# A change to a kernel

A Trainium2 kernel in raw Bass. Each change is traced through the code before it is run; then its result is given, and at the end why.

## The inputs

From the reference program:

~~~python
kernel_name = 'mk_conv_preact_d4_conv_nchw128_r2_915550'
~~~

The reference program's inputs, by name, type and shape:

~~~text
x: float32 [4, 64, 128, 128]
L0_conv_ln_w: float32 [64]
L0_conv_ln_b: float32 [64]
L0_conv_qkv_w: float32 [192, 64]
L0_conv_proj_w: float32 [64, 64]
L0_conv_proj_b: float32 [64]
L1_conv_w_experts: float32 [4, 64, 4, 3, 3]
L1_conv_conv_w: float32 [16, 64, 1, 1]
L1_conv_conv_b: float32 [16]
L1_conv_fc_w: float32 [256, 4096]
L1_conv_fc_b: float32 [256]
L2_conv_in_proj_w: float32 [64, 64]
L2_conv_conv2d_w: float32 [64, 1, 3, 3]
L2_conv_conv2d_b: float32 [64]
L2_conv_dw_w: float32 [64, 1, 3, 3]
L2_conv_dw_b: float32 [64]
L2_conv_dw_ln_g: float32 [64]
L2_conv_dw_ln_b: float32 [64]
L2_conv_off_w: float32 [8, 64]
L2_conv_off_b: float32 [8]
L2_conv_x_proj_w: float32 [10, 64]
L2_conv_dt_w: float32 [64, 8]
L2_conv_dt_b: float32 [64]
L2_conv_A_logs: float32 [64, 1]
L2_conv_Ds: float32 [64]
L2_conv_out_ln_g: float32 [64]
L2_conv_out_ln_b: float32 [64]
L2_conv_out_proj_w: float32 [64, 64]
L3_conv_w3: float32 [64, 64, 3, 3]
L3_conv_w1: float32 [64, 64]
L3_conv_b: float32 [64, 64]
~~~

## The kernel

This version passes the check below. Parts that the changes do not touch are left out, as marked.

~~~python
from contextlib import ExitStack
import concourse.bass as bass
from concourse import mybir
F32 = mybir.dt.float32
BF16 = mybir.dt.bfloat16
I32 = mybir.dt.int32
ALU = mybir.AluOpType
ACT = mybir.ActivationFunctionType
AX = mybir.AxisListType
BATCH, C, H, W = 4, 64, 128, 128
P = 2 * C
PAIRS = BATCH // 2
PIX = H * W
ROWS = 4
CH = ROWS * W
NT = H // ROWS
# ... lines 17 to 19 left out
HEADS, HD = 8, 8
# ... lines 21 to 23 left out
EXPERTS, RED, FC = 4, 16, 256
DT_RANK = 8
PW = W + 2
BASE = 5
XBASE = 1
PROWS = H + BASE + 1
GN_EPS, LN_EPS = 1e-5, 1e-6
MAXR = 128
TAPS = [(dy, dx) for dy in (-1, 0, 1) for dx in (-1, 0, 1)]
NTAP = len(TAPS)
# ... lines 34 to 39 stand in the diff
for _name, _n in (("ln_w", 1), ("ln_b", 1), ("proj_b", 1), ("conv2d_b", 1), ("dw_b", 1), ("dw_ln_g", 1),
                  ("dw_ln_b", 1), ("dt_b", 1), ("A_logs", 1), ("Ds", 1), ("out_ln_g", 1), ("out_ln_b", 1),
                  ("fc_b", EXPERTS), ("conv2d_w", 9), ("dw_w", 9), ("experts", EXPERTS * 36), ("l3_b", C)):
# ... lines 43 to 60 left out
CREDIT = 2
def after(t):
    return t + 1 + CREDIT
def reuse(t):
    return t - 1 + CREDIT
def program(nc, x, vec, mat, dts, rows, fc, sel, far_sel, cst, out):
    ctx = ExitStack()
    with ctx:
        def sb(name, shape, dt=F32):
            return ctx.enter_context(nc.sbuf_tensor(name, shape, dt))
        def sem(name):
            return ctx.enter_context(nc.semaphore(name))
        X = sb("X", [P, H, W])
        PAD = sb("PAD", [P, PROWS, PW])
        VECS = sb("VECS", [P, NVEC])
        DTS = sb("DTS", [DT_RANK, 3 * C])
        ROWV = sb("ROWV", [P, 2 * RED + 4 * 16])
        CSTS = sb("CSTS", [P, NCST])
        WQ, WK, WV, WPROJ, WIN, WZ, WB, WC = (sb(n, [P, P]) for n in
            ("WQ", "WK", "WV", "WPROJ", "WIN", "WZ", "WB", "WC"))
# ... lines 81 to 88 stand in the diff
        SM = sb("SM", [P, 64])
        OUTB = sb("OUTB", [P, 1])
        SELB = sb("SELB", [WROWS, NTAP, P], BF16)
        FSEL = sb("FSEL", [ROWS * SG, ROWS, P])
        IDB = sb("IDB", [P, P], BF16)
        RI = sb("RI", [P, 1], I32)
# ... lines 95 to 98 left out
        def cs(name):
            a, n = CST[name]
            return CSTS[:, a:a + n]
        def vc(name, j=0, n=1):
            a = VEC[name][0] + j
            return VECS[:, a:a + n]
        def mt(name, lo=0, hi=P):
            a, n = MAT[name]
            return MATS[lo:hi, a:a + n]
        ident = cs("ident")
        PSUM = ctx.enter_context(nc.psum_tensor("PSUM", [P, 8, 512], F32))
        class Region:
            def __init__(self):
                self.at = 0
            def take(self, *shape):
                n = 1
                for d in shape:
                    n *= d
                a = REG[:, self.at:self.at + n]
                self.at += n
                assert self.at <= NREG, self.at
                if len(shape) == 2:
                    a = a.rearrange("p (a b) -> p a b", a=shape[0])
                if len(shape) == 3:
                    a = a.rearrange("p (a b c) -> p a b c", a=shape[0], b=shape[1])
                if len(shape) == 4:
                    a = a.rearrange("p (a b c d) -> p a b c d", a=shape[0], b=shape[1], c=shape[2])
# ... lines 126 to 131 stand in the diff
        SFAS = r.take(2, TW * TW)
        STB = r.take(TW, 2, TW)
        both = r.at
# ... lines 135 to 145 left out
        MHS = r.take(2, 6)
# ... lines 147 to 160 left out
        r = Region()
        OFF = r.take(H, 16)
# ... lines 163 to 169 stand in the diff
        HT = r.take(3, 64)
        W9 = r.take(ROWS, 2 * HALF, SG)
        WPART = r.take(ROWS, WROWS).bitcast(BF16).rearrange("p y (h n) -> p y h n", h=2)
        WTB = r.take(2, CH).bitcast(BF16)
        PRD = r.take(2, CH)
        FAR = r.take(3, ROWS * SG)
# ... lines 176 to 183 left out
        load = sem("load")
        const_ready = sem("const_ready")
        settled = sem("settled")
        const_pe = sem("const_pe")
        const_act = sem("const_act")
        const_dve = sem("const_dve")
        x_in = [sem(f"x_in{j}") for j in range(4)]
        stats_done = sem("stats_done")
        gn_dve, gn_pe, gn_act = sem("gn_dve"), sem("gn_pe"), sem("gn_act")
        names = {}
        def steps(*ns):
# ... lines 195 to 202 stand in the diff
        tok_dve, tok_zero = sem("tok_dve"), sem("tok_zero")
        sf_dve = sem("sf_dve")
        mha_pe, mha_act = sem("mha_pe"), sem("mha_act")
        mh_qm, mh_s, mh_mx, mh_nmx, mh_exp, mh_rec, mh_pn, mh_pt, mh_ptc, mh_vm, mh_pv = steps(
            "mh_qm", "mh_s", "mh_mx", "mh_nmx", "mh_exp", "mh_rec", "mh_pn", "mh_pt", "mh_ptc", "mh_vm", "mh_pv")
        so_dve, so_pe, so_act, so_zero = sem("so_dve"), sem("so_pe"), sem("so_act"), sem("so_zero")
        o_e, o_tr, o_at, o_mm, o_x = steps("o_e", "o_tr", "o_at", "o_mm", "o_x")
        fc_in = sem("fc_in")
        l1_xn, l1_mm, l1_x = steps("l1_xn", "l1_mm", "l1_x")
# ... lines 212 to 218 stand in the diff
        far_step, far_w, far_tr, far_wt, far_b = (sem(n) for n in ("far_step", "far_w", "far_tr", "far_wt", "far_b"))
        rad_dve, rad_pe = sem("rad_dve"), sem("rad_pe")
        (df_zero, df_ht, df_abs, df_hat, df_w9, df_hi, df_r1, df_mid, df_lo, df_tr, df_wt, df_w, df_p, df_acc, df_xs,
         df_add) = (sem(n) for n in ("df_zero", "df_ht", "df_abs", "df_hat", "df_w9", "df_hi", "df_r1", "df_mid", "df_lo",
                                     "df_tr", "df_wt", "df_w", "df_p", "df_acc", "df_xs", "df_add"))
        far_xs = sem("far_xs")
        (sc_z, sc_bc, sc_abs, sc_exp, sc_ln, sc_delta, sc_u, sc_da, sc_bx, sc_h, sc_hc, sc_y, sc_cen, sc_sq, sc_var,
         sc_lv, sc_rs, sc_t, sc_x) = (sem(n) for n in (
            "sc_z", "sc_bc", "sc_abs", "sc_exp", "sc_ln", "sc_delta", "sc_u", "sc_da", "sc_bx", "sc_h", "sc_hc",
            "sc_y", "sc_cen", "sc_sq", "sc_var", "sc_lv", "sc_rs", "sc_t", "sc_x"))
        l3_xn, l3_mm, l3_o = steps("l3_xn", "l3_mm", "l3_o")
        out_dma = [sem(f"out_dma{k}") for k in range(2)]
        def settle(eng):
            eng.sem_inc(settled, 1)
# ... lines 233 to 235 left out
        def credit(eng, *sems):
            for s in sems:
                eng.sem_inc(s, CREDIT)
        block = ctx.enter_context(nc.Block())
        def xch(t):
            return X[:, bass.ds(t * ROWS, ROWS), :]
        def pch(t, base=BASE, dy=0, dx=0):
# ... lines 243 to 248 stand in the diff
            for lo in (0, C):
                sp.dma_start(VECS[lo:lo + C, :], vec).then_inc(load, 16)
                sp.dma_start(MATS[lo:lo + C, :], mat).then_inc(load, 16)
            sp.dma_start(DTS[:, :], dts).then_inc(load, 16)
            sp.dma_start(ROWV[:, :], rows).then_inc(load, 16)
# ... lines 254 to 258 left out
            with sp.Fori(0, PAIRS) as pair:
                sp.wait_ge(l3_o, pair * NT + CREDIT)
                for j in range(4):
                    sp.dma_start(X[:, j * H // 4:(j + 1) * H // 4, :],
                                 x[bass.ds(pair * P, P), j * H // 4:(j + 1) * H // 4, :]).then_inc(x_in[j], 16)
                sp.wait_ge(o_x, pair * NS + NS + CREDIT)
# ... lines 265 to 273 left out
        def expand(dve, k, st):
            a = AFF[:, bass.ds(st, 1), :, :].rearrange("p o (j s) (r c) -> p (o j) s r c", s=2, r=3)
            for b in range(2):
                for s in range(2):
                    first = EXPD[b * 64:b * 64 + 64, k, 0, s * C + b:s * C + b + 1]
# ... lines 279 to 330 left out
        def far_pe(pe, t, reach):
            with pe.Fori(0, reach * 2 + 1) as _:
                with pe.Fori(0, reach * 2 + ROWS) as d:
                    ys = pe.snap(t * ROWS + d - reach)
                    with pe.If(ys >= 0):
                        with pe.If(ys < H):
# ... lines 337 to 339 left out
                            pe.transpose(PSUM[0:ROWS * SG, ACC, 0:P], FAR[:, 2, :], ident).then_inc(far_tr, 1)
                            pe.wait_ge(far_wt, turn)
                            for y in range(ROWS):
                                ins = pe.matmul(PSUM[:, ZB, y * W:(y + 1) * W], FSEL[:, y, :],
                                                FWT[0:ROWS * SG, :], start=True, stop=True)
                            ins.then_inc(far_b, 1)
            pe.reg_add(far_pe_done, far_pe_done, 1)
# ... lines 347 to 360 stand in the diff
            return T * n + (m + 1 + CREDIT)
        PE_SUMS, POOL_SUMS = PE_TAPS, NTAP - 1 - PE_TAPS
        def product_buffer(q):
            return (q if q < PE_TAPS else q - 1) % 2
        assert (NTAP - 1) % 2 == 0
        def sample_and_scan_dve(dve, pair, stats):
# ... lines 367 to 369 left out
            def step(c, k, on):
                T = pair * NT + c
                def product(q):
                    if not on(0):
                        return
                    dy, dx = TAPS[q]
                    dve.wait_ge(df_w, turn(T, q))
                    if q == PE_TAPS:
                        dve.wait_ge(sc_y, reuse(T))
# ... lines 379 to 430 left out
        def sample_and_scan_pool(pool, pair):
# ... lines 432 to 439 left out
            def step(c, k, on):
                T = pair * NT + c
                if on(-2):
                    pool.wait_ge(sc_ln, after(T - 2))
                    pool.tensor_tensor(RL, RL, AB, ALU.add).then_inc(sc_delta, 1)
                    pool.wait_ge(sc_delta, after(T - 2))
                    pool.wait_ge(sc_y, after(T - 3))
                    pool.tensor_tensor(UU, RL, XS[:, k, :], ALU.mult).then_inc(sc_u, 1)
                if on(1):
                    pool.wait_ge(df_hat, after(T + 1))
                    pool.wait_ge(df_lo, after(T))
                    for j in range(3):
                        ins = pool.tensor_tensor(
                            W9[:, :, 3 * j:3 * j + 3, :].rearrange("p y d g -> p d y g"),
                            ht[:, j, :, 1, :].unsqueeze(1).broadcast_to([P, 3, ROWS, SG]), ht[:, :, :, 0, :], ALU.mult)
                    ins.then_inc(df_w9, 1)
                if on(2):
                    pool.wait_ge(df_w9, after(T + 1))
                    pool.tensor_tensor(HT, offs[:, bass.ds((c + 2) * 64, 64)].unsqueeze(1).broadcast_to([P, 3, 64]),
                                       cs("shift").unsqueeze(2).broadcast_to([P, 3, 64]), ALU.subtract).then_inc(df_ht, 1)
                if on(1):
                    pool.wait_ge(df_hi, after(T + 1))
                    pool.tensor_tensor(w9h, w9h, part(0), ALU.subtract).then_inc(df_r1, 1)
                    pool.wait_ge(df_mid, after(T + 1))
                    pool.tensor_tensor(part(2), w9h, part(1), ALU.subtract).then_inc(df_lo, 1)
                if on(0):
                    for m in range(POOL_SUMS):
                        q = PE_TAPS + 1 + m
                        pool.wait_ge(df_p, turn(T, q))
                        if m == 0:
                            pool.wait_ge(df_xs, after(T))
                        else:
                            pool.wait_ge(df_add, summed(T, m - 1, POOL_SUMS))
                        pool.tensor_tensor(XS[:, k, :], XS[:, k, :], PRD[:, product_buffer(q), :], ALU.add).then_inc(df_add, 1)
            pipeline(pool, step)
        def sample_and_scan_act(act, pair):
# ... lines 476 to 478 left out
            def step(c, k, on):
                T = pair * NT + c
                if on(-3):
                    act.wait_ge(sc_cen, after(T - 3))
                    act.wait_ge(sc_x, after(T - 4))
                    act.activation(RS2, PSUM[:, MB, :], ACT.Square).then_inc(sc_sq, 1)
                if on(-2):
                    act.wait_ge(sc_delta, after(T - 2))
                    act.wait_ge(sc_h, after(T - 3))
                    act.activation(DA, RL, ACT.Exp, scale=SM[:, 9:10]).then_inc(sc_da, 1)
                if on(-1):
                    act.wait_ge(sc_z, after(T - 1))
                    act.activation(AB, PSUM[:, ZB, :], ACT.Abs, bias=vc("dt_b")).then_inc(sc_abs, 1)
                    act.wait_ge(sc_u, after(T - 2))
                    act.wait_ge(sc_da, after(T - 2))
                    act.activation(RL, PSUM[:, ZB, :], ACT.Relu, bias=vc("dt_b"))
                    act.wait_ge(sc_abs, after(T - 1))
                    act.activation(AB, AB, ACT.Exp, scale=-1.0).then_inc(sc_exp, 1)
                if on(1):
                    act.wait_ge(df_w9, after(T + 1))
                    act.wait_ge(df_tr, after(T))
                    act.activation(part(0), w9h, ACT.Copy).then_inc(df_hi, 1)
                if on(2):
                    act.wait_ge(df_ht, after(T + 2))
                    act.activation(HT, HT, ACT.Abs).then_inc(df_abs, 1)
                    act.wait_ge(df_abs, after(T + 2))
                    act.activation(HT, HT, ACT.Relu, bias=1.0, scale=-1.0).then_inc(df_hat, 1)
                if on(1):
                    act.wait_ge(df_r1, after(T + 1))
                    act.activation(part(1), w9h, ACT.Copy).then_inc(df_mid, 1)
                if on(-1):
                    act.wait_ge(sc_exp, after(T - 1))
                    act.activation(AB, AB, ACT.Ln, bias=1.0).then_inc(sc_ln, 1)
                if on(-3):
                    act.wait_ge(sc_var, after(T - 3))
                    act.activation(RS2, PSUM[:, MB, :], ACT.Ln, bias=GNE[:, 1:2]).then_inc(sc_lv, 1)
                    act.wait_ge(sc_lv, after(T - 3))
                    act.activation(RS2, RS2, ACT.Exp, scale=-0.5).then_inc(sc_rs, 1)
                if on(1):
                    act.wait_ge(df_tr, after(T + 1))
                    act.activation(WTB[0:WROWS, (k + 1) % 2, :], TB, ACT.Copy).then_inc(df_wt, 1)
            pipeline(act, step)
        def sample_and_scan_pe(pe, pair):
            settle(pe)
            reach = pe.value_load(RI[0:1, 0:1], min_val=0, max_val=MAXR)
            def step(c, k, on):
# ... lines 525 to 565 left out
                if on(1):
                    pe.wait_ge(df_lo, after(T + 1))
# ... lines 568 to 573 left out
                if on(-2):
                    pe.wait_ge(sc_y, after(T - 2))
                    pe.wait_ge(sc_lv, after(T - 3))
                    pe.matmul(PSUM[:, MB, :], cs("center"), YY, start=True, stop=True)
# ... lines 578 to 586 stand in the diff
            dve.reg_mov(far_dve_turn, 0)
            dve.wait_ge(load, 16 * 9)
            for w in (WQ, WK, WV, WPROJ, WIN, WOUT, WZ, WB, WC):
# ... lines 590 to 599 left out
            dve.tensor_scalar(NOT3[:, :], cs("mask3"), -1.0, 1.0, ALU.mult, ALU.add).then_inc(const_dve, 1)
            dve.wait_ge(const_dve, 2)
            for s in range(2):
# ... lines 603 to 606 left out
                dve.tensor_copy(WCONV[p:q, s, :], mt("conv", p, q))
# ... lines 608 to 610 left out
                dve.tensor_scalar(WOUT[p:q, p:q], mt("out_proj", p, q), vc("out_ln_g")[p:q], None, ALU.mult)
                dve.tensor_tensor(WL3[p:q, :, p:q], mt("w3", p, q).rearrange("p (t o) -> p t o", t=9),
                                  cs("mask3")[p:q, p:q].unsqueeze(1).broadcast_to([C, 9, C]), ALU.mult)
                dve.tensor_tensor(NOT3[p:q, p:q], mt("w1", p, q), NOT3[p:q, p:q], ALU.mult).then_inc(const_dve, 1)
            dve.wait_ge(const_dve, 4)
# ... lines 616 to 624 stand in the diff
                p, q = s * C, s * C + C
                dve.tensor_copy(WZ[p:q, p:q], PSUM[p:q, 0, 0:C])
            dve.tensor_copy(OUTB[:, :], PSUM[:, 1, 0:1])
            dve.tensor_copy(WOUT2[:, :], PSUM[:, 2, 0:P])
            dve.wait_ge(const_act, 1)
            dve.tensor_scalar(SM[:, 9:10], SM[:, 10:11], -1.0, None, ALU.mult).then_inc(const_ready, 1)
            def group_norm(n):
                dve.wait_ge(stats_done, (n + 1) * NT)
                settle(dve)
                dve.bn_aggr(SM[:, 0:2], STATS[:, :, :]).then_inc(gn_dve, 1)
                dve.wait_ge(gn_pe, n * 2 + 1)
                dve.wait_ge(gn_dve, n * 5 + 1)
                dve.tensor_tensor(SM[:, 2:3], SM[:, 0:1], PSUM[:, 7, 0:1], ALU.subtract).then_inc(gn_dve, 1)
                dve.wait_ge(gn_dve, n * 5 + 2)
                dve.scalar_tensor_tensor(out=SM[:, 3:4], in0=SM[:, 2:3], scalar=SM[:, 2:3], in1=SM[:, 1:2],
                                         op0=ALU.mult, op1=ALU.add).then_inc(gn_dve, 1)
                dve.wait_ge(gn_act, n + 1)
                dve.reciprocal(SM[:, 5:6], SM[:, 6:7]).then_inc(gn_dve, 1)
                dve.wait_ge(gn_dve, n * 5 + 4)
                dve.scalar_tensor_tensor(out=SM[:, 4:5], in0=PSUM[:, 7, 0:1], scalar=-1.0, in1=SM[:, 5:6],
                                         op0=ALU.mult, op1=ALU.mult).then_inc(gn_dve, 1)
            def stats(t, s):
                dve.bn_stats(STATS[:, bass.ds(s, 1), :], xch(t)).then_inc(stats_done, 1)
            with dve.Fori(0, PAIRS) as pair:
                for j in range(4):
                    dve.wait_ge(x_in[j], pair * 16 + 16)
                    settle(dve)
# ... lines 652 to 664 stand in the diff
                dve.memset(EXPD, 0.0).then_inc(tok_zero, 1)
                dve.wait_ge(tok_zero, pair + 1)
                settle(dve)
                for s in range(2):
                    with dve.Fori(0, NS) as i:
                        p, q = s * C, s * C + C
                        dve.tensor_reduce(
                            STB[p:q, bass.ds(i + 1, 1), s, 1:1 + NS],
                            PAD[p:q, bass.ds(i * 8 + BASE, 8), 1:1 + W].rearrange("p r (b q) -> p b r q", q=8),
                            AX.XY, ALU.add).then_inc(tok_dve, 1)
# ... lines 675 to 830 left out
                with dve.Fori(0, NT // 2) as i:
                    for k in range(2):
# ... lines 833 to 835 left out
                        dve.tensor_tensor(xch(t), img(PSUM[:, k, :]), xch(t), ALU.add).then_inc(l1_x, 1)
# ... lines 837 to 841 left out
                with dve.Fori(0, NT // 2) as i:
                    for k in range(2):
# ... lines 844 to 864 stand in the diff
                dve.tensor_reduce(SM[0:1, 17:18], PSUM[0:1, 0, 0:P], AX.X, ALU.max).then_inc(rad_dve, 1)
                dve.wait_ge(rad_pe, pair * 2 + 2)
                dve.tensor_scalar(SM[:, 18:19], PSUM[:, 0, P:P + 1], 1.0, None, ALU.is_gt)
                dve.tensor_scalar(SM[:, 19:20], PSUM[:, 0, P:P + 1], MAXR - 1.0, 1.0, ALU.min, ALU.add).then_inc(rad_dve, 1)
                dve.wait_ge(rad_dve, pair * 5 + 3)
                dve.tensor_tensor(RI[:, :], SM[:, 18:19], SM[:, 19:20], ALU.mult).then_inc(rad_dve, 1)
# ... lines 871 to 876 left out
                with dve.Fori(0, NT // 2) as i:
                    for k in range(2):
# ... lines 879 to 881 left out
                        dve.wait_ge(out_dma[k], (pair * (NT // 2) + i + 1) * 16)
                        dve.scalar_tensor_tensor(out=img(OBUF[:, k, :]), in0=img(PSUM[:, k, :]), scalar=SM[:, 8:9],
# ... lines 884 to 900 stand in the diff
                sample_and_scan_pool(pool, pair)
                pool.wait_ge(sc_x, (pair + 1) * NT + CREDIT)
                settle(pool)
# ... lines 904 to 911 stand in the diff
            act.activation(SM[:, 10:11], vc("A_logs"), ACT.Exp).then_inc(const_act, 1)
            def group_norm(n):
                act.wait_ge(gn_pe, n * 2 + 2)
                act.activation(SM[:, 6:7], PSUM[:, 7, 1:2], ACT.Sqrt, bias=GNE[:, 0:1]).then_inc(gn_act, 1)
                act.wait_ge(gn_dve, n * 5 + 5)
            def normed(t, o, s):
                act.activation(o, xch(t), ACT.Identity, bias=NM, scale=RSTD).then_inc(s, 1)
            with act.Fori(0, PAIRS) as pair:
                group_norm(pair * 4)
# ... lines 921 to 936 stand in the diff
                act.wait_ge(ln0_yb, (pair + 1) * NT + CREDIT)
                settle(act)
                with act.Fori(0, NS // 2) as i:
                    S = [pair * NS + i * 2 + k for k in range(2)]
                    st = [i * 2 + k for k in range(2)]
                    for k in range(2):
                        act.wait_ge(sp_tr, reuse(S[k]))
                        act.activation(STG[:, k, :].rearrange("p (b r q) -> p b r q", b=NS, r=8),
                                       PAD[:, bass.ds(st[k] * 8 + BASE, 8), 1:1 + W].rearrange("p r (b q) -> p b r q", q=8),
                                       ACT.Identity).then_inc(sp_stage, 1)
                    for k in range(2):
                        act.wait_ge(sp_tr, after(S[k]))
                        act.wait_ge(sp_fold, reuse(S[k]))
                        act.activation(PIXT[:, k, :].rearrange("p (a b) -> p a b", a=2),
                                       PSUM[:, 2 + 2 * k:4 + 2 * k, :], ACT.Copy).then_inc(sp_pixt, 1)
                    for k in range(2):
                        act.wait_ge(sp_sub, after(S[k]))
                        act.activation(LG[:, k, :, :], LG[:, k, :, :], ACT.Exp, scale=C ** -0.5 / 64).then_inc(sp_exp, 1)
# ... lines 955 to 958 left out
                with act.Fori(0, NH // 2) as i:
                    N = [pair * NH + i * 2 + k for k in range(2)]
                    for k in range(2):
                        act.wait_ge(mh_nmx, after(N[k]))
                        act.wait_ge(mh_pt, reuse(N[k]))
                        for h in range(2):
                            ins = act.activation(PB[:, k, h, :], PSUM[:, 2 + k, h * TOK:(h + 1) * TOK], ACT.Exp,
                                                 bias=MHS[:, k, 2 + h:3 + h], scale=HD ** -0.5,
# ... lines 967 to 977 left out
                with act.Fori(0, NS // 2) as i:
                    S = [pair * NS + i * 2 + k for k in range(2)]
                    for k in range(2):
                        act.wait_ge(o_tr, after(S[k]))
                        act.wait_ge(o_mm, reuse(S[k]))
                        act.activation(WST[:, k, :].unsqueeze(1), STT[:, bass.ds(i * 2 + k, 1), :], ACT.Identity)
                        act.activation(ATB[:, k, :].rearrange("p (a b) -> p a b", a=2),
                                       PSUM[:, 2 * k:2 * k + 2, :], ACT.Copy).then_inc(o_at, 1)
# ... lines 986 to 991 left out
                with act.Fori(0, NT // 2) as i:
                    for k in range(2):
                        t = i * 2 + k
                        act.wait_ge(in_mm, reuse(pair * NT + t))
                        normed(t, img(i_xn[:, k, :]), in_xn)
# ... lines 997 to 1024 stand in the diff
                settle(act)
                with act.Fori(0, NT) as t:
                    normed(t, pch(t), l3_xn)
        @block.tensor
        def _(pe):
# ... lines 1030 to 1037 left out
            pe.matmul(PSUM[:, 1, 0:1], PLAIN[:, :], vc("out_ln_b"), start=True, stop=True)
            pe.matmul(PSUM[:, 2, 0:P], cs("center"), WOUT[:, :], start=True, stop=True).then_inc(const_pe, 1)
            pe.wait_ge(const_ready, 1)
            def group_norm(n):
                pe.wait_ge(gn_dve, n * 5 + 1)
# ... lines 1043 to 1064 stand in the diff
                    S = [pair * NS + i * 2 + k for k in range(2)]
                    for k in range(2):
                        pe.wait_ge(sp_stage, after(S[k]))
                        pe.wait_ge(sp_log, reuse(S[k]))
# ... lines 1069 to 1073 left out
                        pe.wait_ge(sp_pixt, reuse(S[k]))
# ... lines 1075 to 1078 left out
                    for k in range(2):
                        pe.wait_ge(sp_e, after(S[k]))
                        pe.wait_ge(sp_pixt, after(S[k]))
                        pe.wait_ge(sp_acc, reuse(S[k]))
# ... lines 1083 to 1170 left out
                with pe.Fori(0, NT // 2) as i:
                    for k in range(2):
                        t = i * 2 + k
                        pe.wait_ge(l1_x, reuse(pair * NT + t))
                        conv(k, WL1, t).then_inc(l1_mm, 1)
                group_norm(pair * 4 + 2)
                with pe.Fori(0, NT // 2) as i:
                    for k in range(2):
                        T = pair * NT + i * 2 + k
                        pe.wait_ge(in_xn, after(T))
                        pe.wait_ge(in_cp, reuse(T))
                        pe.matmul(PSUM[:, k, :], WIN[:, :], i_xn[:, k, :], start=True, stop=True).then_inc(in_mm, 1)
                pe.wait_ge(in_cp, (pair + 1) * NT + CREDIT)
                settle(pe)
# ... lines 1185 to 1214 stand in the diff
                pe.matmul(PSUM[:, 0, P:P + 1], cs("one")[0:1, :], SM[0:1, 17:18], start=True, stop=True).then_inc(rad_pe, 1)
                pe.wait_ge(rad_dve, pair * 5 + 5)
                sample_and_scan_pe(pe, pair)
                group_norm(pair * 4 + 3)
                pe.wait_ge(l3_xn, (pair + 1) * NT + CREDIT)
                settle(pe)
                with pe.Fori(0, NT // 2) as i:
                    for k in range(2):
                        t = i * 2 + k
                        pe.wait_ge(l3_o, reuse(pair * NT + t))
                        conv(k, WL3, t).then_inc(l3_mm, 1)
# ... lines 1226 to 1293 left out
~~~

## The check

Each version is built for the chip and then run in the instruction-level simulator with its race detector on. The run must end, and the outputs must be finite and agree with the reference within bounds. A version can fail by a data race, a semaphore race, a deadlock, NaN or inf, wrong values, a read of memory that it has not written, or a refusal by the build. The simulator fills memory that was never written with NaN and refuses most reads of bytes that still belong to an earlier tile.

## Change 1, to the kernel above

~~~diff
--- before.py
+++ after.py
@@ -34,6 +34,7 @@
 HALF = 5
 PARTS = 3
 WROWS = PARTS * HALF * SG
+DW1_VECTOR, DW2_VECTOR = 4, 5
 PE_TAPS = 4
 VEC = {}
 _at = 0
@@ -81,8 +82,8 @@
         WOUT2, GNE = sb("WOUT2", [P, P]), sb("GNE", [P, 2])
         WOFF = sb("WOFF", [P, 2, 2, GROUP])
         WCONV = sb("WCONV", [P, 2, RED])
-        WDW1 = sb("WDW1", [P, 9, P])
-        WDW2 = sb("WDW2", [P, 9, P])
+        WDW1 = sb("WDW1", [P, NTAP - DW1_VECTOR, P])
+        WDW2 = sb("WDW2", [P, NTAP - DW2_VECTOR, P])
         WL3 = sb("WL3", [P, 9, P])
         WL1 = sb("WL1", [P, 9, P])
         STATS = sb("STATS", [P, NT, 6])
@@ -126,6 +127,7 @@
                 return a
         r = Region()
         n_xn, n_sq, n_rs, n_y = (r.take(2, CH) for _ in range(4))
+        n_cen = r.take(2, 2, CH)
         r = Region()
         AFF = r.take(NS, NS, 9)
         EXPD = r.take(2, 8, 2 * C)
@@ -163,7 +165,7 @@
         l2at = r.at
         i_xn = r.take(2, CH)
         r.at = l2at
-        d_xb, d_sq, d_rs, d_y = (r.take(2, CH) for _ in range(4))
+        d_acc, d_xb, d_sq, d_rs, d_y = (r.take(2, CH) for _ in range(5))
         r.at = l2at
         MXR = r.take(P)
         r.at = l2at
@@ -195,8 +197,8 @@
             for n in ns:
                 names[n] = sem(n)
             return [names[n] for n in ns]
-        ln0_xn, ln0_cen, ln0_sq, ln0_var, ln0_ln, ln0_rs, ln0_y, ln0_yb = steps(
-            "ln0_xn", "ln0_cen", "ln0_sq", "ln0_var", "ln0_ln", "ln0_rs", "ln0_y", "ln0_yb")
+        ln0_xn, ln0_cen, ln0_cc, ln0_sq, ln0_var, ln0_ln, ln0_rs, ln0_y, ln0_yb = steps(
+            "ln0_xn", "ln0_cen", "ln0_cc", "ln0_sq", "ln0_var", "ln0_ln", "ln0_rs", "ln0_y", "ln0_yb")
         (sp_stage, sp_lgt, sp_tr, sp_pixt, sp_log, sp_mx, sp_sub, sp_exp, sp_sum, sp_rec, sp_aff, sp_e, sp_fold,
          sp_acc) = steps("sp_stage", "sp_lgt", "sp_tr", "sp_pixt", "sp_log", "sp_mx", "sp_sub", "sp_exp", "sp_sum",
                          "sp_rec", "sp_aff", "sp_e", "sp_fold", "sp_acc")
@@ -212,7 +214,8 @@
         l1_pool = sem("l1_pool")
         rt_pe, rt_dve, rt_act = sem("rt_pe"), sem("rt_dve"), sem("rt_act")
         in_xn, in_mm, in_cp = steps("in_xn", "in_mm", "in_cp")
-        d1_mm, d1_act = steps("d1_mm", "d1_act")
+        d1_mm, d1_sum, d1_act = steps("d1_mm", "d1_sum", "d1_act")
+        d1_tap, d2_tap = ([sem(f"{n}{k}") for k in range(2)] for n in ("d1_tap", "d2_tap"))
         border = sem("border")
         d2_mm, d2_xb, d2_cen, d2_sq, d2_var, d2_ln, d2_rs, d2_y, d2_g, d2_off, d2_o = steps(
             "d2_mm", "d2_xb", "d2_cen", "d2_sq", "d2_var", "d2_ln", "d2_rs", "d2_y", "d2_g", "d2_off", "d2_o")
@@ -243,6 +246,17 @@
             return PAD[:, bass.ds(t * ROWS + (base + dy), ROWS), 1 + dx:1 + dx + W]
         def img(a):
             return a.rearrange("p (r w) -> p r w", r=ROWS)
+        def in_turn(eng, n, ahead, behind, step):
+            lo = behind + behind % 2
+            hi = n - ahead - (n - ahead) % 2
+            def peeled(first, last):
+                for i in range(first, last):
+                    step(i, i % 2, lambda d: 0 <= i + d < n)
+            peeled(-ahead, lo)
+            with eng.Fori(lo // 2, hi // 2) as j:
+                for b in range(2):
+                    step(j * 2 + b, b, lambda d: True)
+            peeled(hi, n + behind)
         NM, RSTD = SM[:, 4:5], SM[:, 5:6]
         @block.sync
         def _(sp):
@@ -347,14 +361,7 @@
             pe.wait_ge(far_xs, pe.snap(far_pe_done, min_val=1))
             settle(pe)
         def pipeline(eng, step):
-            def peeled(first, last):
-                for c in range(first, last):
-                    step(c, c % 2, lambda d: 0 <= c + d < NT)
-            peeled(-2, 4)
-            with eng.Fori(2, NT // 2 - 1) as i:
-                for k in range(2):
-                    step(i * 2 + k, k, lambda d: True)
-            peeled(NT - 2, NT + 3)
+            in_turn(eng, NT, 2, 3, step)
         def turn(T, q):
             return T * NTAP + (q + 1 + CREDIT)
         def summed(T, m, n):
@@ -578,9 +585,20 @@
                     pe.wait_ge(sc_t, after(T - 3))
                     pe.matmul(PSUM[:, OB2, :], WOUT2[:, :], YY, start=True, stop=True).then_inc(sc_cen, 1)
             pipeline(pe, step)
+        def taps_done(i, j, n):
+            return i * n + (j + 1 + CREDIT)
+        def vector_tap(dve, i, t, j, n, acc, base, weights, done):
+            dy, dx = TAPS[j]
+            if j == 0:
+                ins = dve.tensor_scalar(img(acc), pch(t, base, dy, dx), vc(weights, 0), None, ALU.mult)
+            else:
+                dve.wait_ge(done, taps_done(i, j - 1, n))
+                ins = dve.scalar_tensor_tensor(out=img(acc), in0=pch(t, base, dy, dx), scalar=vc(weights, j), in1=img(acc),
+                                               op0=ALU.mult, op1=ALU.add)
+            ins.then_inc(done, 1)
         @block.vector
         def _(dve):
-            credit(dve, ln0_y, sp_log, sp_mx, sp_sub, sp_sum, sp_rec, sp_aff, sp_e, sp_acc, mh_qm, mh_mx, mh_nmx,
+            credit(dve, ln0_xn, ln0_cc, ln0_y, *d1_tap, d1_sum, *d2_tap, d2_xb, sp_log, sp_mx, sp_sub, sp_sum, sp_rec, sp_aff, sp_e, sp_acc, mh_qm, mh_mx, mh_nmx,
                    mh_rec, mh_pn, mh_vm, o_e, o_x, l1_x, in_cp, d2_y, d2_o, l3_o)
             credit(dve, df_p, df_xs, sc_bx, sc_h, sc_hc, sc_y, sc_t, sc_x)
             dve.reg_mov(far_dve_step, 0)
@@ -616,9 +634,9 @@
             for s in range(2):
                 p, q = s * C, s * C + C
                 dve.tensor_tensor(WL3[p:q, 4, p:q], WL3[p:q, 4, p:q], NOT3[p:q, p:q], ALU.add)
-            for w, name in ((WDW1, "conv2d_w"), (WDW2, "dw_w")):
-                for j in range(9):
-                    dve.tensor_scalar(w[:, j, :], ident, vc(name, j), None, ALU.mult)
+            for w, name, first in ((WDW1, "conv2d_w", DW1_VECTOR), (WDW2, "dw_w", DW2_VECTOR)):
+                for j in range(first, NTAP):
+                    dve.tensor_scalar(w[:, j - first, :], ident, vc(name, j), None, ALU.mult)
             dve.tensor_reduce(SM[:, 8:9], vc("l3_b", 0, C), AX.X, ALU.add).then_inc(const_dve, 1)
             dve.wait_ge(const_pe, 1)
             for s in range(2):
@@ -652,13 +670,26 @@
                     with dve.Fori(j * NT // 4, (j + 1) * NT // 4) as t:
                         dve.bn_stats(STATS[:, bass.ds(t, 1), :], xch(t)).then_inc(stats_done, 1)
                 group_norm(pair * 4)
-                with dve.Fori(0, NT // 2) as i:
-                    for k in range(2):
-                        T = pair * NT + i * 2 + k
-                        dve.wait_ge(ln0_rs, after(T))
-                        dve.wait_ge(ln0_yb, reuse(T))
-                        dve.scalar_tensor_tensor(out=n_y[:, k, :], in0=PSUM[:, k, :], scalar=vc("ln_w"),
-                                                 in1=n_rs[:, k, :], op0=ALU.mult, op1=ALU.mult).then_inc(ln0_y, 1)
+                dve.wait_ge(gn_dve, pair * 20 + 5)
+                settle(dve)
+                def step(i, b, there):
+                    T = [pair * NT + i * 2 + k for k in range(2)]
+                    if there(-2):
+                        for k in range(2):
+                            dve.wait_ge(ln0_rs, after(T[k] - 4))
+                            dve.wait_ge(ln0_yb, reuse(T[k] - 4))
+                            dve.scalar_tensor_tensor(out=n_y[:, k, :], in0=n_cen[:, b, k, :], scalar=vc("ln_w"),
+                                                     in1=n_rs[:, k, :], op0=ALU.mult, op1=ALU.mult).then_inc(ln0_y, 1)
+                    if there(0):
+                        for k in range(2):
+                            dve.wait_ge(ln0_cen, reuse(T[k]))
+                            dve.tensor_scalar(img(n_xn[:, k, :]), xch(i * 2 + k), RSTD, NM, ALU.mult,
+                                              ALU.add).then_inc(ln0_xn, 1)
+                    if there(-1):
+                        for k in range(2):
+                            dve.wait_ge(ln0_cen, after(T[k] - 2))
+                            dve.tensor_scalar(n_cen[:, 1 - b, k, :], PSUM[:, k, :], 1.0, None, ALU.mult).then_inc(ln0_cc, 1)
+                in_turn(dve, NT // 2, 0, 2, step)
                 dve.wait_ge(ln0_yb, (pair + 1) * NT + CREDIT)
                 dve.memset(STB, 0.0)
                 dve.memset(SFAS, 0.0)
@@ -844,21 +875,55 @@
                         t = i * 2 + k
                         dve.wait_ge(in_mm, after(pair * NT + t))
                         dve.tensor_scalar(pch(t), img(PSUM[:, k, :]), 1.0, None, ALU.mult).then_inc(in_cp, 1)
+                dve.wait_ge(in_cp, (pair + 1) * NT + CREDIT)
+                settle(dve)
                 with dve.Fori(0, NT // 2) as i:
-                    for k in range(2):
-                        t = i * 2 + k
-                        T = pair * NT + t
-                        dve.wait_ge(d2_rs, after(T))
-                        dve.wait_ge(d2_off, reuse(T))
-                        dve.scalar_tensor_tensor(out=d_y[:, k, :], in0=PSUM[:, 2 + k, :], scalar=vc("dw_ln_g"),
-                                                 in1=d_rs[:, k, :], op0=ALU.mult, op1=ALU.mult).then_inc(d2_y, 1)
-                    for k in range(2):
-                        t = i * 2 + k
-                        dve.wait_ge(d2_off, after(pair * NT + t))
-                        dve.tensor_tensor(OFF[:, bass.ds(t * ROWS, ROWS), :],
-                                          PSUM[:, 6 + k, 0:64].rearrange("p (a b) -> p a b", a=ROWS),
-                                          ROWV[:, 2 * RED:].rearrange("p (a b) -> p a b", a=ROWS),
-                                          ALU.add).then_inc(d2_o, 1)
+                    T = [pair * NT + i * 2 + k for k in range(2)]
+                    for j in range(DW1_VECTOR):
+                        for k in range(2):
+                            if j == 0:
+                                dve.wait_ge(d1_act, reuse(T[k]))
+                            vector_tap(dve, pair * (NT // 2) + i, i * 2 + k, j, DW1_VECTOR, d_acc[:, k, :], BASE,
+                                       "conv2d_w", d1_tap[k])
+                    for k in range(2):
+                        dve.wait_ge(d1_mm, after(T[k]))
+                        dve.wait_ge(d1_tap[k], taps_done(pair * (NT // 2) + i, DW1_VECTOR - 1, DW1_VECTOR))
+                        dve.tensor_tensor(d_acc[:, k, :], PSUM[:, k, :], d_acc[:, k, :], ALU.add).then_inc(d1_sum, 1)
+                dve.wait_ge(border, pair * 2 + 2)
+                settle(dve)
+                def step(i, b, there):
+                    T = [pair * NT + i * 2 + k for k in range(2)]
+                    def taps(first, last):
+                        if there(0):
+                            for j in range(first, last):
+                                for k in range(2):
+                                    if j == 0:
+                                        dve.wait_ge(d2_xb, reuse(T[k]))
+                                    vector_tap(dve, pair * (NT // 2) + i, i * 2 + k, j, DW2_VECTOR, d_acc[:, k, :], XBASE,
+                                               "dw_w", d2_tap[k])
+                    taps(0, DW2_VECTOR // 2)
+                    if there(-2):
+                        for k in range(2):
+                            dve.wait_ge(d2_rs, after(T[k] - 4))
+                            dve.wait_ge(d2_off, reuse(T[k] - 4))
+                            dve.scalar_tensor_tensor(out=d_y[:, k, :], in0=PSUM[:, 2 + k, :], scalar=vc("dw_ln_g"),
+                                                     in1=d_rs[:, k, :], op0=ALU.mult, op1=ALU.mult).then_inc(d2_y, 1)
+                    taps(DW2_VECTOR // 2, DW2_VECTOR)
+                    if there(0):
+                        for k in range(2):
+                            dve.wait_ge(d2_mm, after(T[k]))
+                            dve.wait_ge(d2_tap[k], taps_done(pair * (NT // 2) + i, DW2_VECTOR - 1, DW2_VECTOR))
+                            dve.wait_ge(d2_cen, reuse(T[k]))
+                            dve.scalar_tensor_tensor(out=d_xb[:, k, :], in0=PSUM[:, k, :], scalar=vc("dw_b"),
+                                                     in1=d_acc[:, k, :], op0=ALU.add, op1=ALU.add).then_inc(d2_xb, 1)
+                    if there(-3):
+                        for k in range(2):
+                            dve.wait_ge(d2_off, after(T[k] - 6))
+                            dve.tensor_tensor(OFF[:, bass.ds((i * 2 + k - 6) * ROWS, ROWS), :],
+                                              PSUM[:, 6 + k, 0:64].rearrange("p (a b) -> p a b", a=ROWS),
+                                              ROWV[:, 2 * RED:].rearrange("p (a b) -> p a b", a=ROWS),
+                                              ALU.add).then_inc(d2_o, 1)
+                in_turn(dve, NT // 2, 0, 3, step)
                 dve.wait_ge(d2_o, (pair + 1) * NT + CREDIT)
                 dve.tensor_reduce(SM[:, 16:17], OFF, AX.XY, ALU.max, apply_absolute_value=True).then_inc(rad_dve, 1)
                 dve.wait_ge(rad_pe, pair * 2 + 1)
@@ -884,17 +949,25 @@
                                                  in1=xch(t), op0=ALU.add, op1=ALU.add).then_inc(l3_o, 1)
         @block.gpsimd
         def _(pool):
-            credit(pool, ln0_yb, df_ht, df_w9, df_r1, df_lo, df_add, sc_delta, sc_u)
+            credit(pool, ln0_yb, ln0_sq, df_ht, df_w9, df_r1, df_lo, df_add, sc_delta, sc_u)
             pool.memset(PAD[:, :, :], 0.0).then_inc(border, 1)
             with pool.Fori(0, PAIRS) as pair:
-                with pool.Fori(0, NT // 2) as i:
-                    for k in range(2):
-                        t = i * 2 + k
-                        pool.wait_ge(ln0_y, after(pair * NT + t))
-                        if k == 0:
-                            pool.wait_ge(border, pair * 2 + 1)
-                        pool.tensor_tensor(pch(t), img(n_y[:, k, :]),
-                                           vc("ln_b").unsqueeze(2).broadcast_to([P, ROWS, W]), ALU.add).then_inc(ln0_yb, 1)
+                def step(i, b, there):
+                    T = [pair * NT + i * 2 + k for k in range(2)]
+                    if there(-1):
+                        for k in range(2):
+                            pool.wait_ge(ln0_cc, after(T[k] - 2))
+                            pool.wait_ge(ln0_var, reuse(T[k] - 2))
+                            v = n_cen[:, 1 - b, k, :]
+                            pool.tensor_tensor(n_sq[:, k, :], v, v, ALU.mult).then_inc(ln0_sq, 1)
+                    if there(-2):
+                        for k in range(2):
+                            pool.wait_ge(ln0_y, after(T[k] - 4))
+                            pool.tensor_tensor(pch(i * 2 + k - 4), img(n_y[:, k, :]),
+                                               vc("ln_b").unsqueeze(2).broadcast_to([P, ROWS, W]), ALU.add).then_inc(ln0_yb, 1)
+                pool.wait_ge(border, pair * 2 + 1)
+                settle(pool)
+                in_turn(pool, NT // 2, 0, 2, step)
                 pool.wait_ge(d1_act, (pair + 1) * NT + CREDIT)
                 settle(pool)
                 pool.memset(PAD[:, XBASE + H:XBASE + H + 1, :], 0.0).then_inc(border, 1)
@@ -904,8 +977,8 @@
                 pool.memset(PAD[:, BASE - 1:BASE, :], 0.0).then_inc(border, 1)
         @block.scalar
         def _(act):
-            credit(act, ln0_xn, ln0_sq, ln0_ln, ln0_rs, sp_stage, sp_pixt, sp_exp, mh_exp, mh_ptc, o_at, l1_xn, in_xn,
-                   d1_act, d2_xb, d2_sq, d2_ln, d2_rs, d2_g, l3_xn)
+            credit(act, ln0_ln, ln0_rs, sp_stage, sp_pixt, sp_exp, mh_exp, mh_ptc, o_at, l1_xn, in_xn,
+                   d1_act, d2_sq, d2_ln, d2_rs, d2_g, l3_xn)
             credit(act, df_abs, df_hat, df_hi, df_mid, df_wt, sc_abs, sc_exp, sc_ln, sc_da, sc_sq, sc_lv, sc_rs)
             act.wait_ge(load, 16 * 9)
             act.wait_ge(const_dve, 5)
@@ -921,16 +994,9 @@
                 with act.Fori(0, NT // 2) as i:
                     T = [pair * NT + i * 2 + k for k in range(2)]
                     for k in range(2):
-                        act.wait_ge(ln0_cen, reuse(T[k]))
-                        normed(i * 2 + k, img(n_xn[:, k, :]), ln0_xn)
-                    for k in range(2):
-                        act.wait_ge(ln0_cen, after(T[k]))
-                        act.wait_ge(ln0_var, reuse(T[k]))
-                        act.activation(n_sq[:, k, :], PSUM[:, k, :], ACT.Square).then_inc(ln0_sq, 1)
-                    for k in range(2):
                         act.wait_ge(ln0_var, after(T[k]))
                         act.wait_ge(ln0_y, reuse(T[k]))
-                        act.activation(n_rs[:, k, :], PSUM[:, 2 + k, :], ACT.Ln, bias=GNE[:, 1:2]).then_inc(ln0_ln, 1)
+                        act.activation(n_rs[:, k, :], PSUM[:, 4 + k, :], ACT.Ln, bias=GNE[:, 1:2]).then_inc(ln0_ln, 1)
                     for k in range(2):
                         act.wait_ge(ln0_ln, after(T[k]))
                         act.activation(n_rs[:, k, :], n_rs[:, k, :], ACT.Exp, scale=-0.5).then_inc(ln0_rs, 1)
@@ -997,28 +1063,28 @@
                 with act.Fori(0, NT // 2) as i:
                     for k in range(2):
                         t = i * 2 + k
-                        act.wait_ge(d1_mm, after(pair * NT + t))
-                        act.activation(pch(t, XBASE), img(PSUM[:, k, :]), ACT.Silu, bias=vc("conv2d_b")).then_inc(d1_act, 1)
-                with act.Fori(0, NT // 2) as i:
+                        act.wait_ge(d1_sum, after(pair * NT + t))
+                        act.activation(pch(t, XBASE), img(d_acc[:, k, :]), ACT.Silu, bias=vc("conv2d_b")).then_inc(d1_act, 1)
+                def step(i, b, there):
                     T = [pair * NT + i * 2 + k for k in range(2)]
-                    for k in range(2):
-                        act.wait_ge(d2_mm, after(T[k]))
-                        act.wait_ge(d2_cen, reuse(T[k]))
-                        act.activation(d_xb[:, k, :], PSUM[:, k, :], ACT.Identity, bias=vc("dw_b")).then_inc(d2_xb, 1)
-                    for k in range(2):
-                        act.wait_ge(d2_cen, after(T[k]))
-                        act.wait_ge(d2_var, reuse(T[k]))
-                        act.activation(d_sq[:, k, :], PSUM[:, 2 + k, :], ACT.Square).then_inc(d2_sq, 1)
-                    for k in range(2):
-                        act.wait_ge(d2_var, after(T[k]))
-                        act.wait_ge(d2_y, reuse(T[k]))
-                        act.activation(d_rs[:, k, :], PSUM[:, 4 + k, :], ACT.Ln, bias=GNE[:, 1:2]).then_inc(d2_ln, 1)
-                    for k in range(2):
-                        act.wait_ge(d2_ln, after(T[k]))
-                        act.activation(d_rs[:, k, :], d_rs[:, k, :], ACT.Exp, scale=-0.5).then_inc(d2_rs, 1)
-                    for k in range(2):
-                        act.wait_ge(d2_y, after(T[k]))
-                        act.activation(d_y[:, k, :], d_y[:, k, :], ACT.Gelu, bias=vc("dw_ln_b")).then_inc(d2_g, 1)
+                    if there(-2):
+                        for k in range(2):
+                            act.wait_ge(d2_var, after(T[k] - 4))
+                            act.wait_ge(d2_y, reuse(T[k] - 4))
+                            act.activation(d_rs[:, k, :], PSUM[:, 4 + k, :], ACT.Ln, bias=GNE[:, 1:2]).then_inc(d2_ln, 1)
+                        for k in range(2):
+                            act.wait_ge(d2_ln, after(T[k] - 4))
+                            act.activation(d_rs[:, k, :], d_rs[:, k, :], ACT.Exp, scale=-0.5).then_inc(d2_rs, 1)
+                    if there(-1):
+                        for k in range(2):
+                            act.wait_ge(d2_cen, after(T[k] - 2))
+                            act.wait_ge(d2_var, reuse(T[k] - 2))
+                            act.activation(d_sq[:, k, :], PSUM[:, 2 + k, :], ACT.Square).then_inc(d2_sq, 1)
+                    if there(-2):
+                        for k in range(2):
+                            act.wait_ge(d2_y, after(T[k] - 4))
+                            act.activation(d_y[:, k, :], d_y[:, k, :], ACT.Gelu, bias=vc("dw_ln_b")).then_inc(d2_g, 1)
+                in_turn(act, NT // 2, 0, 2, step)
                 sample_and_scan_act(act, pair)
                 group_norm(pair * 4 + 3)
                 act.wait_ge(border, pair * 2 + 3)
@@ -1043,22 +1109,28 @@
                 pe.matmul(PSUM[:, 7, 0:1], cs("pair"), SM[:, 0:1], start=True, stop=True).then_inc(gn_pe, 1)
                 pe.wait_ge(gn_dve, n * 5 + 3)
                 pe.matmul(PSUM[:, 7, 1:2], cs("pair"), SM[:, 3:4], start=True, stop=True).then_inc(gn_pe, 1)
-            def conv(k, w, t, base=BASE):
-                for j, (dy, dx) in enumerate(TAPS):
-                    ins = pe.matmul(img(PSUM[:, k, :]), w[:, j, :], pch(t, base, dy, dx), start=(j == 0), stop=(j == 8))
+            def conv(k, w, t, base=BASE, first=0):
+                for j in range(first, NTAP):
+                    dy, dx = TAPS[j]
+                    ins = pe.matmul(img(PSUM[:, k, :]), w[:, j - first, :], pch(t, base, dy, dx), start=(j == first),
+                                    stop=(j == NTAP - 1))
                 return ins
             with pe.Fori(0, PAIRS) as pair:
                 group_norm(pair * 4)
-                with pe.Fori(0, NT // 2) as i:
+                def step(i, b, there):
                     T = [pair * NT + i * 2 + k for k in range(2)]
-                    for k in range(2):
-                        pe.wait_ge(ln0_xn, after(T[k]))
-                        pe.wait_ge(ln0_y, reuse(T[k]))
-                        pe.matmul(PSUM[:, k, :], cs("center"), n_xn[:, k, :], start=True, stop=True).then_inc(ln0_cen, 1)
-                    for k in range(2):
-                        pe.wait_ge(ln0_sq, after(T[k]))
-                        pe.wait_ge(ln0_ln, reuse(T[k]))
-                        pe.matmul(PSUM[:, 2 + k, :], cs("mean"), n_sq[:, k, :], start=True, stop=True).then_inc(ln0_var, 1)
+                    if there(0):
+                        for k in range(2):
+                            pe.wait_ge(ln0_xn, after(T[k]))
+                            pe.wait_ge(ln0_cc, reuse(T[k]))
+                            pe.matmul(PSUM[:, k, :], cs("center"), n_xn[:, k, :], start=True,
+                                      stop=True).then_inc(ln0_cen, 1)
+                    if there(-1):
+                        for k in range(2):
+                            pe.wait_ge(ln0_sq, after(T[k] - 2))
+                            pe.wait_ge(ln0_ln, reuse(T[k] - 2))
+                            pe.matmul(PSUM[:, 4 + k, :], cs("mean"), n_sq[:, k, :], start=True, stop=True).then_inc(ln0_var, 1)
+                in_turn(pe, NT // 2, 0, 1, step)
                 pe.wait_ge(tok_dve, (pair + 1) * 2 * NS)
                 settle(pe)
                 with pe.Fori(0, NS // 2) as i:
@@ -1185,30 +1257,37 @@
                 with pe.Fori(0, NT // 2) as i:
                     for k in range(2):
                         t = i * 2 + k
-                        pe.wait_ge(d1_act, reuse(pair * NT + t))
-                        conv(k, WDW1, t).then_inc(d1_mm, 1)
+                        pe.wait_ge(d1_sum, reuse(pair * NT + t))
+                        conv(k, WDW1, t, first=DW1_VECTOR).then_inc(d1_mm, 1)
                 pe.wait_ge(border, pair * 2 + 2)
                 settle(pe)
-                with pe.Fori(0, NT // 2) as i:
+                def step(i, b, there):
                     T = [pair * NT + i * 2 + k for k in range(2)]
-                    for k in range(2):
-                        pe.wait_ge(d2_xb, reuse(T[k]))
-                        conv(k, WDW2, i * 2 + k, XBASE).then_inc(d2_mm, 1)
-                    for k in range(2):
-                        pe.wait_ge(d2_xb, after(T[k]))
-                        pe.wait_ge(d2_y, reuse(T[k]))
-                        pe.matmul(PSUM[:, 2 + k, :], cs("center"), d_xb[:, k, :], start=True, stop=True).then_inc(d2_cen, 1)
-                    for k in range(2):
-                        pe.wait_ge(d2_sq, after(T[k]))
-                        pe.wait_ge(d2_ln, reuse(T[k]))
-                        pe.matmul(PSUM[:, 4 + k, :], cs("mean"), d_sq[:, k, :], start=True, stop=True).then_inc(d2_var, 1)
-                    for k in range(2):
-                        pe.wait_ge(d2_g, after(T[k]))
-                        pe.wait_ge(d2_o, reuse(T[k]))
-                        for y in range(ROWS):
-                            ins = pe.matmul(PSUM[:, 6 + k, y * 16:(y + 1) * 16], d_y[:, k, y * W:(y + 1) * W],
-                                            WOFF[:, :, :, :].rearrange("p a s g -> p (a s g)"), start=True, stop=True)
-                        ins.then_inc(d2_off, 1)
+                    def taps(k):
+                        if there(0):
+                            pe.wait_ge(d2_xb, reuse(T[k]))
+                            conv(k, WDW2, i * 2 + k, XBASE, first=DW2_VECTOR).then_inc(d2_mm, 1)
+                    taps(0)
+                    if there(-1):
+                        for k in range(2):
+                            pe.wait_ge(d2_xb, after(T[k] - 2))
+                            pe.wait_ge(d2_y, reuse(T[k] - 2))
+                            pe.matmul(PSUM[:, 2 + k, :], cs("center"), d_xb[:, k, :], start=True, stop=True).then_inc(d2_cen, 1)
+                    taps(1)
+                    if there(-1):
+                        for k in range(2):
+                            pe.wait_ge(d2_sq, after(T[k] - 2))
+                            pe.wait_ge(d2_ln, reuse(T[k] - 2))
+                            pe.matmul(PSUM[:, 4 + k, :], cs("mean"), d_sq[:, k, :], start=True, stop=True).then_inc(d2_var, 1)
+                    if there(-2):
+                        for k in range(2):
+                            pe.wait_ge(d2_g, after(T[k] - 4))
+                            pe.wait_ge(d2_o, reuse(T[k] - 4))
+                            for y in range(ROWS):
+                                ins = pe.matmul(PSUM[:, 6 + k, y * 16:(y + 1) * 16], d_y[:, k, y * W:(y + 1) * W],
+                                                WOFF[:, :, :, :].rearrange("p a s g -> p (a s g)"), start=True, stop=True)
+                            ins.then_inc(d2_off, 1)
+                in_turn(pe, NT // 2, 0, 2, step)
                 pe.wait_ge(rad_dve, pair * 5 + 1)
                 pe.matmul(PSUM[0:1, 0, 0:P], SM[:, 16:17], ident, start=True, stop=True).then_inc(rad_pe, 1)
                 pe.wait_ge(rad_dve, pair * 5 + 2)
~~~

### Trace

1. Hunks in order.
- Constants `DW1_VECTOR, DW2_VECTOR = 4, 5`; `WDW1` shrinks to 5 taps, `WDW2` to 4.
- `n_cen` ([2,2,CH]) and `d_acc` ([2,CH]) are new in `REG`.
- New semaphores: `ln0_cc`, `d1_sum`, `d1_tap[2]`, `d2_tap[2]`.
- `in_turn` generalises `pipeline`; `taps_done` and `vector_tap` are new.
- Credits for `ln0_xn`, `d2_xb` move to DVE, `ln0_sq` to Pool.
- The weight build starts at tap `first`.
- DVE: ln0 pipelined, d1 and d2 taps, sums from banks k and 6+k, y from bank 2+k.
- Pool: squares `n_cen`, `border` wait hoisted.
- ACT: ln0 shrinks to Ln/Exp on bank 4+k, Silu reads `d_acc`, d2 pipelined.
- PE: `conv(first=)`, ln0 and d2 pipelined.

2. `in_turn(eng, 32, 2, 3)`: lo=4, hi=30, peeled(-2,4), `Fori(2,15)`, peeled(30,35), as the old code. With n=16, ahead 0: behind 2 gives 0..1, 2..15, 16..17; behind 1 gives lo=2, tail 16; behind 3 gives lo=4, tail 16..18. Every chunk is visited once.

3. Credits and indices. Each moved semaphore is credited once, by its new producer. Tap j uses `vc(name, j)` on DVE for j<first and `w[:, j-first]` on PE, with `start=(j == first)`. `taps_done(0,0,4)`=3 is the credit plus one increment; pair 1 continues at 16·4. GpSimd touches SBUF only; each DVE instruction has at most one PSUM input. Space: `n_cen` brings its region to 4096+2048=6144 floats, `d_acc` to OFF 2048+5120=7168; `NREG` is left out. Semaphores grow by 6.

4. ln0. DVE reads `RSTD`, `NM` after `gn_dve >= pair * 20 + 5`, the fifth increment of `group_norm(pair * 4)`. `n_xn[k]` reuse waits `ln0_cen, reuse(T[k])`. Bank k: PE waits `ln0_cc, reuse(T)`, the copy of T-2. `n_cen` for chunk pair m is written at step m+1 into slot m%2 and read at step m+2 as `b`=m%2; Pool reads 1-b at step m+1, the same slot.
Is slot m%2 overwritten (step m+3) while pair m is still read? Pool's read: DVE waits `ln0_rs` of pair m at step m+2, which follows var, which follows sq. DVE's own read (y of pair m) is earlier in step m+2 on DVE than the write of pair m+2 in step m+3... step m+3 writes pair m+2 after waiting `ln0_yb, reuse(T-4)`, which is yb of pair m, downstream of y(m). Closed by that wait.
Deadlock: ACT Ln(m) needs y(m-1), issued at DVE step m+1; y(m) at step m+2 needs rs(m). var(m) needs sq(m) at Pool step m+1, before yb(m-1). No cycle.

5. d1. DVE waits `in_cp` fully and settles before reading `PAD`. `d_acc` aliases `i_xn` at `l2at`; `in_cp` complete implies `in_mm` complete, so PE has finished with `i_xn`. Tap 0 waits `d1_act, reuse(T)`. The sum waits `d1_mm` and the last tap. Silu writes chunk t at rows 4t+1..4t+4; chunk t's own taps read rows 4t+4..4t+9, ordered by `d1_sum` after(T). Chunk t-1 reads rows 4t..4t+5: its DVE taps precede `d1_sum(t-1)`, its PE taps precede `d1_mm(t)`. Chunk t+1 reads from 4t+8, clear of the write. Row 0 is a border row as before. Pool's memset of row 129 waits for all `d1_act`. PE's bank reuse waits `d1_sum`. Ordered throughout.

6. d2, `d_acc` and bank k. DVE waits `border >= pair*2+2`, which follows all `d1_act`. Tap 0 waits `d2_xb, reuse(T)`. xb(i) waits `d2_cen, reuse(T)`, cen of pair i-1, issued at PE step i after `taps(0)`, needing xb(i-1) and y(i-2). y(i-2) sits in DVE step i before xb(i). No cycle there.

7. d2, y against off. DVE step i: y(pair i-2) waits `d2_off, reuse(T-4)`, off of pair i-3, issued at the end of PE step i-1. That off waits `d2_o, reuse`, o of pair i-4, issued at the end of DVE step i-1, after xb(i-1), needing only off(i-4). PE step i-1 earlier needs y(i-3), xb(i-2), sq(i-2) (ACT step i-1), ln(i-3) (ACT step i-1 start), g(i-3) (ACT step i-1 end). ACT step i-1: ln(i-3) needs var(i-3) from PE step i-2 and y(i-4). sq(i-2) needs cen(i-2), PE step i-1 middle. g(i-3) needs y(i-3). y(i-2) needs rs(i-2), ACT step i start, needing var(i-2), PE step i-1. All dependencies point backward. Tail: PE step 17 off(15) needs o(14) at DVE step 17, which needs off(14); y(15) at DVE 17 needs off(14) from PE 16. DVE 18 does o(15). Terminates.

8. d2 buffers. Bank 2+k: cen(m) written at PE step m+1 after `d2_y` of m-1; y(m-1) follows rs, var, sq(m-1), so ACT's read is also done. Do ACT's Square and DVE's y read bank 2+k together? y(m) waits rs(m), downstream of sq(m); sq(m+1) follows cen(m+1), which follows y(m). Serialised. Bank 4+k: var waits `d2_ln` reuse. Bank 6+k: off waits `d2_o` reuse. `d_sq`: waits `d2_var` reuse. `d_rs`: waits `d2_y` reuse. `d_y`: waits `d2_off` reuse.

9. First writes across phases. d2 tap into bank k by PE follows `border`, hence all `d1_sum`. ln0's var moves to banks 4,5 at the start of a pair; the prior users are the scan of the previous pair, ended before l3, and `group_norm` chains through `x_in` and `l3_o`. After ln0, the superpixel phase writes banks 2..5 after `tok_dve`, downstream of `ln0_yb` complete. After d2, PE writes bank 0 after `rad_dve`, which follows all `d2_o`.

10. Removed `normed` in ACT's ln0: ACT's `group_norm` still ends in `gn_dve` wait. `n_cen` aliases region bytes last used in the previous pair by later phases; `n_xn` first write by DVE follows `x_in`, which follows `l3_o`. If `OBUF`, the source of the previous pair's output DMA, lies in `REG` within 4096..6144, it shares bytes with `n_cen`, and `n_xn` previously lay over 0..1024 under the same condition. `OBUF`'s allocation is left out.

11. After ln0, `dve.memset(STB...)`, `EXPD` follow `ln0_yb` complete, which follows every `n_cen` reader. The scan's first writes at `l2at` (`HT`, `W9`) follow lines that are left out; Pool's start of `sample_and_scan_pool` is unprinted, and `d_y` has moved up by 1024 floats, while `rad_dve` gating of DVE and PE is unchanged. The same-engine sums `d_acc` read-after-write are all held by `d1_tap`/`d2_tap` waits.

12. Weighing. No cycle, race, or index fault appears in the printed lines. The riskiest new access is PE's overwrite of bank 2+k two steps before DVE's y of the next pair, closed by `pe.wait_ge(d2_y, reuse(T[k] - 2))`; next is `n_cen` reuse, closed by `dve.wait_ge(ln0_yb, reuse(T[k] - 4))`. Residual risk lies in `NREG` and unprinted aliasing. The forecast is a pass.

Verdict before the run: it passes the check (chance of passing: 77 in 100).

### Result

The version passed the check.

## Why change 1 passed

A near version deadlocked:

~~~text
DeadlockException: Deadlock detected!
simulate(): machine quiescent with 5 timeline(s) still parked — deadlock:
  Core 0: DVE waits for an instruction of its own.
  The program has branches, so an instruction said to be still to come may never run.
  Core 0: DVE is stuck at I-8355 (FusedRegOps, just before kernel.py:595): d1_tap (Sem174) is 5 and must be >= 7. DVE I-1315 (TensorScalarPtr, kernel.py:592) adds 1 on each pass of its loop, and DVE is stuck in that loop at I-8355; 7 more instructions would add to it.
[cut]
~~~

From that version to this one (the hunks that bear on the fault; 2 others are left out):

~~~diff
--- before.py
+++ after.py
@@ -215,8 +215,9 @@
         rt_pe, rt_dve, rt_act = sem("rt_pe"), sem("rt_dve"), sem("rt_act")
         in_xn, in_mm, in_cp = steps("in_xn", "in_mm", "in_cp")
-        d1_mm, d1_tap, d1_sum, d1_act = steps("d1_mm", "d1_tap", "d1_sum", "d1_act")
+        d1_mm, d1_sum, d1_act = steps("d1_mm", "d1_sum", "d1_act")
+        d1_tap, d2_tap = ([sem(f"{n}{k}") for k in range(2)] for n in ("d1_tap", "d2_tap"))
         border = sem("border")
-        d2_mm, d2_tap, d2_xb, d2_cen, d2_sq, d2_var, d2_ln, d2_rs, d2_y, d2_g, d2_off, d2_o = steps(
-            "d2_mm", "d2_tap", "d2_xb", "d2_cen", "d2_sq", "d2_var", "d2_ln", "d2_rs", "d2_y", "d2_g", "d2_off", "d2_o")
+        d2_mm, d2_xb, d2_cen, d2_sq, d2_var, d2_ln, d2_rs, d2_y, d2_g, d2_off, d2_o = steps(
+            "d2_mm", "d2_xb", "d2_cen", "d2_sq", "d2_var", "d2_ln", "d2_rs", "d2_y", "d2_g", "d2_off", "d2_o")
         far_step, far_w, far_tr, far_wt, far_b = (sem(n) for n in ("far_step", "far_w", "far_tr", "far_wt", "far_b"))
         rad_dve, rad_pe = sem("rad_dve"), sem("rad_pe")
@@ -585,12 +586,12 @@
                     pe.matmul(PSUM[:, OB2, :], WOUT2[:, :], YY, start=True, stop=True).then_inc(sc_cen, 1)
             pipeline(pe, step)
-        def taps_done(T, j, n):
-            return T * n + (j + 1 + CREDIT)
-        def vector_tap(dve, T, t, j, n, acc, base, weights, done):
+        def taps_done(i, j, n):
+            return i * n + (j + 1 + CREDIT)
+        def vector_tap(dve, i, t, j, n, acc, base, weights, done):
             dy, dx = TAPS[j]
             if j == 0:
                 ins = dve.tensor_scalar(img(acc), pch(t, base, dy, dx), vc(weights, 0), None, ALU.mult)
             else:
-                dve.wait_ge(done, taps_done(T, j - 1, n))
+                dve.wait_ge(done, taps_done(i, j - 1, n))
                 ins = dve.scalar_tensor_tensor(out=img(acc), in0=pch(t, base, dy, dx), scalar=vc(weights, j), in1=img(acc),
                                                op0=ALU.mult, op1=ALU.add)
@@ -598,5 +599,5 @@
         @block.vector
         def _(dve):
-            credit(dve, ln0_xn, ln0_cc, ln0_y, d1_tap, d1_sum, d2_tap, d2_xb, sp_log, sp_mx, sp_sub, sp_sum, sp_rec, sp_aff, sp_e, sp_acc, mh_qm, mh_mx, mh_nmx,
+            credit(dve, ln0_xn, ln0_cc, ln0_y, *d1_tap, d1_sum, *d2_tap, d2_xb, sp_log, sp_mx, sp_sub, sp_sum, sp_rec, sp_aff, sp_e, sp_acc, mh_qm, mh_mx, mh_nmx,
                    mh_rec, mh_pn, mh_vm, o_e, o_x, l1_x, in_cp, d2_y, d2_o, l3_o)
             credit(dve, df_p, df_xs, sc_bx, sc_h, sc_hc, sc_y, sc_t, sc_x)
@@ -883,8 +884,9 @@
                             if j == 0:
                                 dve.wait_ge(d1_act, reuse(T[k]))
-                            vector_tap(dve, T[k], i * 2 + k, j, DW1_VECTOR, d_acc[:, k, :], BASE, "conv2d_w", d1_tap)
+                            vector_tap(dve, pair * (NT // 2) + i, i * 2 + k, j, DW1_VECTOR, d_acc[:, k, :], BASE,
+                                       "conv2d_w", d1_tap[k])
                     for k in range(2):
                         dve.wait_ge(d1_mm, after(T[k]))
-                        dve.wait_ge(d1_tap, taps_done(T[k], DW1_VECTOR - 1, DW1_VECTOR))
+                        dve.wait_ge(d1_tap[k], taps_done(pair * (NT // 2) + i, DW1_VECTOR - 1, DW1_VECTOR))
                         dve.tensor_tensor(d_acc[:, k, :], PSUM[:, k, :], d_acc[:, k, :], ALU.add).then_inc(d1_sum, 1)
                 dve.wait_ge(border, pair * 2 + 2)
~~~

The change could most easily have broken in the DVE tap chain of d1. That loop runs `for j` outside and `for k` inside, so the taps of two chunks alternate. Each tap after the first reads `acc` from the tap before it. The Trainium skill, "VectorE: DVE Perf Modes", states that the pipeline drain does not make a same-engine read-after-write safe, and `dve.wait_ge(done, taps_done(i, j - 1, n))` supplies the order.

The rule that decides the case comes from the code: `taps_done` is right only if its semaphore gets n increments per index, in index order. `d1_tap[k]` with index `pair * (NT // 2) + i` meets that. Each semaphore goes from 2 to 6 on trip 0 against waits of 3, 4, 5 and 6, and pair 1 first waits for 67 after starting at 66.

The near version shared one `d1_tap` indexed by `T[k]`. The credit gives 2, the two `j == 0` taps give 4, and tap 1 of `k = 0` passes its wait for 3 and gives 5. Tap 1 of `k = 1` then needs 1·4 + 0 + 1 + 2 = 7. That matches "is 5 and must be >= 7" at I-8355. Only DVE, which is stuck there, increments that semaphore. A run on the chip: not run.

The trace in hindsight. Step 3 decided it with `taps_done(0,0,4)`=3, which holds because each `k` has its own semaphore; it did not run the alternation of `k` by hand. Steps 4, 6 and 7 rightly found no cycle.

Step 12 is false in "two steps before DVE's y of the next pair": `d2_y, reuse(T[k] - 2)` guards cen(m) at PE step m+1 against y(m-1), the previous pair, issued at DVE step m+1.

Step 9 guessed the scan's banks, and steps 3, 10 and 11 rested on left-out lines (`NREG`, `OBUF`, the start of the scan). The result settles these for the check: the build accepted the space and the 6 new semaphores, and the simulator reported no race.

To carry over. When chained steps of two buffers are interleaved on one engine and each step waits on a count, run the first trip in issue order and compare the semaphore's value with each wait. A formula of index × n needs one semaphore per buffer, or all n increments of one index issued before the next index begins.
